# A change to a kernel

A Trainium2 kernel in raw Bass for eight cores. Each change is traced through the code before it is run; then its result is given, and at the end why.

## The inputs

From the reference program:

~~~python
kernel_name = 'mk_seq_postln_d1_jaxref_2048_784d1f'
def setup_inputs(seed: int = 0):
    np.random.seed(seed)
    _w = jnp.asarray
    def _L0_attn_setup():
        import jax, jax.numpy as jnp
        import numpy as np
        NUM_HEADS = 16
        HEAD_DIM = 128
        key = jax.random.key(seed)
        x = jax.random.normal(key, (2, 2048, 2048), dtype=jnp.float32)
        return {'x': x}
    _L0_attn_in = _L0_attn_setup()
    def _L0_ffn_setup():
        import jax, jax.numpy as jnp
        import numpy as np
        from jax import lax
        H = 2048
        I = 1408
        E = 16
        TOP_K = 6
        IS = 2 * I
        def _swiglu(x, w13_, w2_):
            gu = x @ w13_.T
            g, u = jnp.split(gu, 2, axis=-1)
            return jax.nn.silu(g) * u @ w2_.T
        key = jax.random.key(seed)
        ks = jax.random.split(key, 6)
        return {'hidden_states': jax.random.normal(ks[0], (1, 2048, H), jnp.float32), 'gate_w': jax.random.normal(ks[1], (E, H), jnp.float32) * 0.02, 'w13': jax.random.normal(ks[2], (E, 2 * I, H), jnp.float32) * 0.02, 'w2': jax.random.normal(ks[3], (E, H, I), jnp.float32) * 0.02, 'sw13': jax.random.normal(ks[4], (2 * IS, H), jnp.float32) * 0.02, 'sw2': jax.random.normal(ks[5], (H, IS), jnp.float32) * 0.02}
    _L0_ffn_in = _L0_ffn_setup()
    _d = {
        "L0_attn_x": _L0_attn_in["x"],
        "L0_ffn_gate_w": _L0_ffn_in["gate_w"],
        "L0_ffn_w13": _L0_ffn_in["w13"],
        "L0_ffn_w2": _L0_ffn_in["w2"],
        "L0_ffn_sw13": _L0_ffn_in["sw13"],
        "L0_ffn_sw2": _L0_ffn_in["sw2"],
    }
    _x0 = _d["L0_attn_x"]
    _d["L0_attn_x"] = jax.random.normal(jax.random.fold_in(jax.random.key(seed), 1), (4, 2048, 2048), dtype=_x0.dtype)
    del _x0
    return _d
~~~

## The kernel

This version passes the check below. Parts that the changes do not touch are left out, as marked.

~~~python
import numpy as np
import ml_dtypes
import concourse.bass as bass
import concourse.mybir as mybir
from concourse import bacc
from concourse.bass_utils import run_bass_kernel_spmd
F32 = mybir.dt.float32
BF16 = mybir.dt.bfloat16
I32 = mybir.dt.int32
I16 = mybir.dt.int16
U32 = mybir.dt.uint32
U8 = mybir.dt.uint8
AF = mybir.ActivationFunctionType
ALU = mybir.AluOpType
AX = mybir.AxisListType
B = 4
L = 2048
H = 2048
NH = 16
NT = 8
NE = 16
IC = 11
SCALE = 1.0 / float(np.sqrt(128.0))
CBIG = 1.0e30
CAP = 1024
TORD = [0, 4, 1, 5, 2, 6, 3, 7]
N_LIST = [16, 14, 12, 10, 8, 6, 4, 2]
SEQ = [0, 7, 1, 6, 2, 5, 3, 4]
STEPS = 8 * NH
JORD = [x for i in range(11) for x in (i, 11 + i)]
SJORD = [x for i in range(22) for x in (i, 22 + i)]
def build_program(nc):
    d_xmy = nc.dram_tensor("xmy", [1024, H], F32, kind="ExternalInput").ap()
    d_xkv = nc.dram_tensor("xkv", [L, H], F32, kind="ExternalInput").ap()
    d_w13 = nc.dram_tensor("w13t", [NE, 22, 128, 2048], F32, kind="ExternalInput").ap()
    d_sw13 = nc.dram_tensor("sw13t", [44, 128, 2048], F32, kind="ExternalInput").ap()
    d_w2 = nc.dram_tensor("w2t", [NE, 2, IC, 128, 1024], F32, kind="ExternalInput").ap()
    d_sw2 = nc.dram_tensor("sw2t", [4, IC, 128, 1024], F32, kind="ExternalInput").ap()
    d_gw = nc.dram_tensor("gwt", [16, 128, 16], F32, kind="ExternalInput").ap()
    d_id = nc.dram_tensor("identb", [128, 128], BF16, kind="ExternalInput").ap()
    d_mask = nc.dram_tensor("maskb", [128, 256], BF16, kind="ExternalInput").ap()
    d_one = nc.dram_tensor("onesb", [128, 128], BF16, kind="ExternalInput").ap()
    d_lts = nc.dram_tensor("ltsm", [128, 128], BF16, kind="ExternalInput").ap()
    d_gcon = nc.dram_tensor("gcon", [128, 48], F32, kind="ExternalInput").ap()
    d_tokid = nc.dram_tensor("tokid", [128, 8], I32, kind="ExternalInput").ap()
    d_out = nc.dram_tensor("out", [1024, H], F32, kind="ExternalOutput").ap()
    d_x1 = nc.dram_tensor("x1rows", [1024, H], BF16, kind="Internal").ap()
    d_list = nc.dram_tensor("toklist", [128 * 128, 1], I32, kind="Internal").ap()
    d_ybase = nc.dram_tensor("ybase", [128, NE * 32], F32, kind="ExternalInput").ap()
    d_y = nc.dram_tensor("yrows", [2 * CAP, H], BF16, kind="Internal").ap()
    d_yaddr = nc.dram_tensor("yaddr", [1, NE * 32], I32, kind="Internal").ap()
    y_bytes = d_y.bitcast(U8).rearrange("r c -> (r c)")
    from contextlib import ExitStack
    with ExitStack() as ctx:
        def sb(name, cols, dt):
            return ctx.enter_context(nc.sbuf_tensor(name, [128, cols], dt))
        def sem(name):
            return ctx.enter_context(nc.semaphore(name))
        stream = sb("stream", NT * H, F32)
        xt = sb("xt", NT * H, BF16)
        arena = sb("arena", 29696, BF16)
        wbufs = [sb(f"wb{i}", 4096, BF16) for i in range(3)]
        wsbufs = [sb(f"ws{i}", IC * 512, BF16) for i in range(2)]
        idb = sb("idb", 128, BF16)
        oneb = sb("oneb", 128, BF16)
        ltsb = sb("ltsb", 128, BF16)
        maskb = sb("maskb_sb", 256, BF16)
        sgs = [sb("sg0", 512, F32), sb("sg1", 512, F32)]
        comb = sb("comb", NT * 16, F32)
        cidx = sb("cidx", NT * 16, I32)
        tlist = sb("tlist", 128, I32)
        ridx = sb("ridx", NT * 6, I32)
# ... lines 73 to 76 left out
        ps_big = ctx.enter_context(nc.psum_tensor("pb_big", [128, 2048], F32))
        ps_small = ctx.enter_context(nc.psum_tensor("pb_small", [128, 1024], F32))
        pbth = [ctx.enter_context(nc.psum_tensor(f"pbt{i}", [128, 1024], BF16)) for i in "AB"]
        pbs = [ps_big[:, 512 * i:512 * i + 512] for i in range(4)]
        pbs += [ps_small[:, 512 * i:512 * i + 512] for i in range(2)]
        pb4, pb5 = pbs[4], pbs[5]
        s_xin = [sem(f"s_xin{i}") for i in range(NT)]
        s_const = sem("s_const")
        s_constc = sem("s_constc")
        s_kv = [sem(f"s_kv{i}") for i in range(3)]
        s_kt = [sem(f"s_kt{i}") for i in range(2)]
        s_w13 = [sem(f"s_w13{i}") for i in "abc"]
        s_w2 = [sem(f"s_w2{i}") for i in "ab"]
        s_out = sem("s_out")
        s_qk = sem("s_qk")
# ... lines 92 to 117 left out
        s_m1u = sem("s_m1u")
        s_silu = sem("s_silu")
        s_mul = sem("s_mul")
        s_m2 = sem("s_m2")
        s_m2ev = [sem("s_m2ev0"), sem("s_m2ev1")]
        s_y = [sem(f"s_y{i}") for i in range(8)]
        s_cb = [sem(f"s_cb{i}") for i in range(3)]
        s_cbz = sem("s_cbz")
        s_addr = sem("s_addr")
        s_yz = sem("s_yz")
        s_addrd = sem("s_addrd")
        s_comb = sem("s_comb")
        def ar(off, n):
            return arena[:, off:off + n]
        VB = [xt[:, 2048 * i:2048 * i + 2048] for i in range(3)]
        KTB = [xt[:, 6144 + 2048 * i:8192 + 2048 * i] for i in range(2)]
        IDT, ONE = idb[:], oneb[:]
        def s_psum(i):
            return ps_big if i % 2 == 0 else ps_small
        def p_buf(i):
            if i % 2 == 0:
                return xt[:, 10240 + 2048 * (i // 2 % 2):12288 + 2048 * (i // 2 % 2)]
            return xt[:, 14336 + 1024 * (i // 2 % 2):15360 + 1024 * (i // 2 % 2)]
        def pt_buf(i):
            r = i // 2 % 3
            return ar(2048 * r, 2048) if i % 2 == 0 else ar(6144 + 1024 * r, 1024)
        def pt_use(i):
            return 16 * (i // 6 + 1)
        def o_psum(i):
            return pbth[i % 2][:].bitcast(F32)[:, 0:128]
        def junk(n):
            return ar(16384, H) if n == 0 else ar(0, H)
        XR0, YP0, CB0, H0 = 0, 8192, 12288, 18432
        GWS = ar(H0 + 11008, 256)
        def scratch(off, cols):
            return ar(H0 + 4096 + 2 * off, 2 * cols).bitcast(F32)
        def st_tile(tt):
            return stream[:, tt * H:(tt + 1) * H]
        def x1r(tt):
            return ar(tt * H, H)
        def xrow(t):
            return ar(XR0 + (t % 4) * H, H)
        def yslot(i):
            return ar(YP0 + i * 512, 512)
        def cbuf(t):
            return ar(CB0 + (t % 3) * H, H)
        def hcol(k, half):
            return ar(H0 + k * 1024 + half * 512, 512)
        def m1_no(e, k):
            return 22 + e * 11 + k
        def m2_no(e, g, i):
            return 64 + e * 32 + g * 8 + i
        def xr_use(e, t):
            return 2 * e + t // 4 + 1
        def cb_use(e, t):
            return (8 * e + t) // 3 + 1
        def cslot(e, t):
            return (8 * e + t) % 3
        with nc.Block() as block:
            @block.sync
            def _(E):
                for dst, src in ((IDT, d_id), (maskb[:], d_mask), (ONE, d_one), (ltsb[:], d_lts),
                                 (gcon[:], d_gcon), (tokid[:], d_tokid), (scratch(2440, 512), d_ybase)):
                    E.dma_start(out=dst, in_=src).then_inc(s_const, 16)
                def turn_keys(h):
                    E.wait_ge(s_kv[h % 3], 16 * (h // 3 + 1))
                    if h >= 2:
                        E.wait_ge(s_qk, 8 * (h - 1))
                    E.dma_start_transpose(out=KTB[h % 2].rearrange("p (k r) -> p k r", r=128), in_=VB[h % 3]
                                          ).then_inc(s_kt[h % 2], 16)
# ... lines 188 to 197 left out
                                          in_=p_buf(i)[:, 0:ncols]).then_inc(s_pt[i % 6], 16)
                E.wait_ge(s_fill, 1)
                for a in range(2 * CAP // 128):
                    E.dma_start(out=d_y[a * 128:(a + 1) * 128, :], in_=ar(H0, H)).then_inc(s_yz, 16)
                E.dma_start(out=d_list.rearrange("(p c) o -> p (c o)", p=128), in_=tlist[:]
                            ).then_inc(s_filled, 16)
                for idx, tt in enumerate(SEQ):
# ... lines 205 to 215 left out
                for e in range(NE):
                    if e > 1:
                        E.wait_ge(s_comb, 8 * (e - 1))
                    for g in range(4):
                        n0 = e * 32 + g * 8
# ... lines 221 to 223 left out
                        for i in range(8):
                            n = m2_no(e, g, i)
                            rows = y_bytes[bass.ds(at[i], 128 * 2 * H)].rearrange("(p c) -> p c", p=128)
                            E.wait_ge(s_m2ev[n % 2], n // 2 + 1)
                            E.dma_start(out=rows[:, 0:1024], in_=yslot(i).bitcast(U8),
                                        bounds_check="skip_entire_dma").then_inc(s_y[i], 16)
                        for r in regs:
                            E.free_register(r)
# ... lines 232 to 237 left out
            def _(E):
                def load_v(h):
                    E.dma_start(
                        out=VB[h % 3].rearrange("p (kt d) -> p kt d", kt=16),
                        in_=d_xkv[:, h * 128:(h + 1) * 128].rearrange("(kt p) d -> p kt d", p=128)
                    ).then_inc(s_kv[h % 3], 16)
                def load_w13(j):
                    if j >= 22 + NE * 11:
                        return
                    if j >= 3:
                        E.wait_ge(s_m1u, j - 2)
                    if j < 22:
                        src = d_sw13[2 * j:2 * j + 2]
                    else:
                        e, k = divmod(j - 22, 11)
                        src = d_w13[e, 2 * k:2 * k + 2]
                    E.dma_start(out=wbufs[j % 3][:].rearrange("p (g c) -> p g c", g=2),
                                in_=src.rearrange("g p c -> p g c")).then_inc(s_w13[j % 3], 16)
                def load_w2(wj):
                    if wj >= 8 + NE * 4:
                        return
                    if wj >= 2:
                        E.wait_ge(s_m2, 8 * (wj - 1))
                    if wj < 8:
                        q, hb = divmod(wj, 2)
                        src = d_sw2[q]
                    else:
                        e, r = divmod(wj - 8, 4)
                        hh, hb = divmod(r, 2)
                        src = d_w2[e, hh]
                    E.dma_start(out=wsbufs[wj % 2][:].rearrange("p (i c) -> p i c", i=IC),
                                in_=src[:, :, hb * 512:(hb + 1) * 512].rearrange("i p c -> p i c")
                                ).then_inc(s_w2[wj % 2], 16)
                def fetch_rows(e, t):
                    if e >= NE:
                        return
                    if t >= 4:
                        E.wait_ge(s_tr[1], 8 * e + t - 3)
                    elif e > 0:
                        E.wait_ge(s_tr[1], 8 * e + t - 3)
                    E.indirect_dma_start(
                        out=xrow(t), out_offset=None, in_=d_x1,
                        in_offset=bass.IndirectOffsetOnAxis(
                            ap=tlist[:, e * 8 + t:e * 8 + t + 1].bitcast(U32), axis=0),
                        bounds_check=last_row, oob_is_err=False).then_inc(s_xr[t % 4], 16)
                def fetch_y(e, t):
                    if e < 0:
                        return
                    if t == 0:
                        for i in range(8):
                            E.wait_ge(s_y[i], 16 * 4 * (e + 1))
                    if 8 * e + t >= 3:
                        E.wait_ge(s_comb, 8 * e + t - 2)
                    E.indirect_dma_start(
                        out=ar(CB0 + cslot(e, t) * H, H), out_offset=None, in_=d_y,
                        in_offset=bass.IndirectOffsetOnAxis(
                            ap=cidx[:, t * 16 + e:t * 16 + e + 1].bitcast(U32), axis=0),
                        bounds_check=last_y, oob_is_err=False).then_inc(s_cb[cslot(e, t)], 16)
# ... lines 296 to 303 left out
                for h in range(NH):
                    if h + 3 < NH:
                        E.wait_ge(s_pv, 8 * (h + 1))
                        load_v(h + 3)
                    if h in (1, 2, 4):
                        load_w13({1: 0, 2: 1, 4: 2}[h])
                    elif h in (3, 6):
                        load_w2({3: 0, 6: 1}[h])
                for j in range(11):
                    load_w13(j + 3)
                    if j == 2:
                        E.wait_ge(s_idx, 1)
                        E.wait_ge(s_filled, 16)
                    if j >= 3:
                        for n in range(6 * (j - 3), 6 * (j - 2)):
                            tt, r = divmod(n, 6)
                            E.indirect_dma_start(
                                out=d_list, out_offset=bass.IndirectOffsetOnAxis(
                                    ap=ridx[:, n:n + 1].bitcast(U32), axis=0),
                                in_=tokid[:, tt:tt + 1], in_offset=None,
                                bounds_check=last_id, oob_is_err=False).then_inc(s_ids, 16)
                for wj in range(4):
                    load_w2(wj + 2)
                for j in range(11, 22):
                    load_w13(j + 3)
                    if j == 13:
                        E.wait_ge(s_list, 16)
                        E.wait_ge(s_x1, 16 * NT)
                        for t in range(4):
                            fetch_rows(0, t)
                for wj in range(4, 8):
                    load_w2(wj + 2)
                    if wj == 4:
                        for t in range(4, 8):
                            fetch_rows(0, t)
                E.wait_ge(s_cbz, 1)
                for e in range(NE):
                    for k in range(11):
                        load_w13(m1_no(e, k) + 3)
                        if k == 1:
                            for t in range(3):
                                fetch_y(e - 1, t)
                        elif 4 <= k <= 8:
                            fetch_y(e - 1, k - 1)
                        if k in (2, 3, 9, 10):
                            fetch_rows(e + 1, {2: 0, 3: 1, 9: 2, 10: 3}[k])
                    for g in range(4):
                        load_w2(8 + e * 4 + g + 2)
                        if g == 0:
                            for t in range(4, 8):
                                fetch_rows(e + 1, t)
                for t in range(8):
                    fetch_y(NE - 1, t)
            @block.tensor
            def _(E):
                def scores(i):
                    h, idx = divmod(i, 8)
                    N = N_LIST[SEQ[idx]]
                    ncols = N * 128
# ... lines 363 to 373 left out
                def values(i):
                    h, idx = divmod(i, 8)
                    N = N_LIST[SEQ[idx]]
# ... lines 377 to 402 left out
                def positions():
                    mask = ar(H0 + 10752, 128)
                    E.wait_ge(s_msk, 1)
                    E.matmul(pb5[:, 0:128], ltsb[:], mask, start=True, stop=False, skip_group_check=True)
                    for t in range(NT):
                        for t2 in range(t + 1, NT):
                            E.matmul(pb5[:, t2 * 16:(t2 + 1) * 16], ONE, mask[:, t * 16:(t + 1) * 16],
                                     start=False, stop=False, skip_group_check=True)
                    for t in range(NT):
                        ins = E.matmul(pb5[:, 128:144], ONE, mask[:, t * 16:(t + 1) * 16],
                                       start=False, stop=(t == NT - 1), skip_group_check=True)
                    ins.then_inc(s_pos, 1)
                def m1(j, widths):
                    wbuf = wbufs[j % 3]
                    E.wait_ge(s_w13[j % 3], 16 * (j // 3 + 1))
                    for part, (free, done) in enumerate(((s_silu, s_m1g), (s_mul, s_m1u))):
                        if j > 0:
                            E.wait_ge(free, j)
                        for hc in range(16):
                            for half in range(2):
                                dst = pbs[2 * part + half][:, 0:512]
                                rhs = xt[:, hc * 1024 + half * 512: hc * 1024 + (half + 1) * 512]
                                if widths is not None:
                                    dst = dst.shape_from_register(widths[half])
                                    rhs = rhs.shape_from_register(widths[half])
                                ins = E.matmul(dst, wbuf[:, part * 2048 + hc * 128: part * 2048 + (hc + 1) * 128],
                                               rhs, start=(hc == 0), stop=(hc == 15), skip_group_check=True)
                        ins.then_inc(done, 1)
                def m2(n, wj, t, width):
                    if n > 1:
                        E.wait_ge(s_m2ev[n % 2], n // 2)
                    dst = pbs[4 + n % 2][:, 0:512]
                    if width is not None:
                        dst = dst.shape_from_register(width)
                    for ici in range(IC):
                        rhs = wsbufs[wj % 2][:, ici * 512:(ici + 1) * 512]
                        if width is not None:
                            rhs = rhs.shape_from_register(width)
                        ins = E.matmul(dst, ar(H0 + ici * 1024 + t * 128, 128), rhs,
                                       start=(ici == 0), stop=(ici == IC - 1), skip_group_check=True)
                    ins.then_inc(s_m2, 1)
                def turn_rows(e, t):
                    if e >= NE:
                        return
                    E.wait_ge(s_xr[t % 4], 16 * xr_use(e, t))
                    for b in range(2):
                        if 8 * e + t > 0:
                            E.wait_ge(s_trev[b], 8 * e + t)
                        for q in range(8):
                            hc = 8 * b + q
                            ins = E.transpose(pbth[b][:, q * 128:(q + 1) * 128],
                                              xrow(t)[:, hc * 128:(hc + 1) * 128], IDT)
                        ins.then_inc(s_tr[b], 1)
                def shared_m2(ihalf):
                    E.wait_ge(s_mul, 11 * (ihalf + 1))
                    if ihalf == 0:
                        E.wait_ge(s_idx, 1)
                    for wj in range(4 * ihalf, 4 * ihalf + 4):
                        E.wait_ge(s_w2[wj % 2], 16 * (wj // 2 + 1))
                        for tt in range(NT):
                            m2(wj * 8 + tt, wj, tt, None)
                        if wj == 4:
                            for t in range(4):
                                turn_rows(0, t)
                        elif wj == 5:
                            for t in range(4, 8):
                                turn_rows(0, t)
                m1(0, None)
                positions()
                for j in range(1, 11):
                    m1(j, None)
                shared_m2(0)
                for j in range(11, 22):
                    m1(j, None)
                shared_m2(1)
                shapes = [E.shape_register(i) for i in range(20)]
# ... lines 479 to 481 left out
                for e in range(NE):
# ... lines 483 to 489 left out
                    for k in range(11):
                        m1(m1_no(e, k), mine[0:2])
                    E.wait_ge(s_mul, m1_no(e, 11))
                    for g in range(4):
                        wj = 8 + e * 4 + g
                        E.wait_ge(s_w2[wj % 2], 16 * (wj // 2 + 1))
                        for i, t in enumerate(TORD):
                            m2(m2_no(e, g, i), wj, t, mine[2 + i])
                        if g < 2:
                            for t in range(4 * g, 4 * g + 4):
                                turn_rows(e + 1, t)
            @block.vector
            def _(E):
                E.memset(tlist[:], 4095)
                E.memset(ar(H0, H), 0.0)
                E.drain().then_inc(s_fill, 1)
                def peak(i):
                    ncols = N_LIST[SEQ[i % 8]] * 128
                    E.wait_ge(s_qk, i + 1)
                    E.reduce_max(stv[:, i % 8:i % 8 + 1], s_psum(i)[:, 0:ncols], axis=AX.X, negate=True)
                def total(j):
                    E.reciprocal(stv[:, 24 + j % 8:25 + j % 8], stv[:, 16 + j % 8:17 + j % 8])
                def add_out(j):
                    h, idx = divmod(j, 8)
                    s = SEQ[idx]
                    if h == 0:
                        E.wait_ge(s_xin[s], 16)
                    E.wait_ge(s_pv, j + 1)
                    dst = stream[:, s * H + h * 128: s * H + (h + 1) * 128]
                    E.scalar_tensor_tensor(out=dst, in0=o_psum(j), scalar=stv[:, 24 + j % 8:25 + j % 8],
                                           in1=dst, op0=ALU.mult, op1=ALU.add).then_inc(s_pvev, 1)
                for i in range(STEPS + 5):
                    if i < STEPS:
# ... lines 523 to 527 left out
                    if i < STEPS:
                        E.tensor_scalar(stv[:, 8 + i % 8:9 + i % 8], stv[:, i % 8:i % 8 + 1], SCALE, None,
                                        op0=ALU.mult).then_inc(s_max, 1)
                    if i >= 5:
                        add_out(i - 5)
                def ln_sums(n, g):
                    for idx in range(4 * g, 4 * g + 4):
                        E.reduce_sum(stv[:, 32 + idx:33 + idx], st_tile(SEQ[idx]), axis=AX.X)
# ... lines 536 to 566 left out
                for g in range(2):
                    ln_stats(0, g)
                    for idx in range(4 * g, 4 * g + 4):
                        tt = SEQ[idx]
                        E.tensor_scalar(x1r(tt), st_tile(tt), stv[:, 48 + idx:49 + idx], stv[:, 72 + idx:73 + idx],
                                        op0=ALU.subtract, op1=ALU.mult).then_inc(s_cast, 1)
                def te(ap):
                    return ap.rearrange("p (t e) -> p t e", e=16)
                def over_e(ap):
                    return ap.unsqueeze(2).to_broadcast([128, 8, 16])
                def over_t(ap):
                    return ap.unsqueeze(1).to_broadcast([128, 8, 16])
                lg, ex, mk, cc = (scratch(128 * i, 128) for i in range(4))
# ... lines 580 to 621 left out
                def place():
                    E.wait_ge(s_pos, 1)
                    E.drain()
                    E.tensor_scalar(ridx[:, 0:16], pb5[:, 128:144], 0.5, 0.25, op0=ALU.mult, op1=ALU.add)
                    E.tensor_copy(pos, pb5[:, 0:128])
                    E.drain()
                    E.tensor_copy(na, ridx[:, 0:16])
                    E.drain()
                    E.tensor_tensor(nb, pb5[:, 128:144], na, op=ALU.subtract)
                    E.tensor_scalar(nd, na, -1.0, 512.0, op0=ALU.mult, op1=ALU.add)
                    E.tensor_tensor(te(ge), te(pos), over_t(na), op=ALU.is_ge)
                    E.drain()
                    E.tensor_tensor(te(ge), te(ge), over_t(nd), op=ALU.mult)
                    E.drain()
                    E.tensor_add(cp, pos, ge)
                    E.drain()
                    E.tensor_copy(cpi, cp)
                    E.tensor_tensor(te(cp), te(cp), over_t(gcon[:, 16:32]), op=ALU.add)
                    E.tensor_scalar(ge, mk, -32768.0, 32768.0, op0=ALU.mult, op1=ALU.add)
                    E.drain()
                    E.tensor_add(cidx[:], cp, ge)
                    E.tensor_scalar(pos.bitcast(I32), cpi, 127, 7, op0=ALU.bitwise_and,
                                    op1=ALU.logical_shift_left)
                    E.drain()
                    E.tensor_scalar(cpi, cpi, 7, None, op0=ALU.logical_shift_right)
                    E.drain()
                    E.tensor_tensor(cp, pos.bitcast(I32), cpi, op=ALU.add)
                    E.drain()
                    E.tensor_tensor(te(cp), te(cp), over_t(gcon[:, 32:48]), op=ALU.add)
                    E.drain()
                    E.tensor_tensor(
                        prod.rearrange("p (t r e) -> p t r e", t=8, r=6),
                        hot.rearrange("p (t r e) -> p t r e", t=8, r=6),
                        te(cp).unsqueeze(2).to_broadcast([128, 8, 6, 16]), op=ALU.mult)
                    E.drain()
                    E.reduce_sum(pos[:, 0:48], prod.rearrange("p (a e) -> p a e", e=16), axis=AX.X)
                    E.drain()
                    E.tensor_copy(ridx[:], pos[:, 0:48])
                    nview = nreg[:].rearrange("p (e i) -> p i e", i=10)
                    for half, cnt in ((0, na), (1, nb)):
                        E.tensor_scalar(nview[:, half, :], cnt, 1.0, None, op0=ALU.max)
                    for i, t in enumerate(TORD):
                        E.tensor_scalar(ge[:, i * 16:(i + 1) * 16], (na, nb)[t // 4], 128.0 * (t % 4), 511.0,
                                        op0=ALU.is_gt, op1=ALU.mult)
                    E.drain()
                    E.tensor_scalar(nview[:, 2:10, :], ge.rearrange("p (i e) -> p i e", e=16), 1.0, None, op0=ALU.add)
                    E.drain().then_inc(s_idx, 1)
                    E.tensor_scalar(ge, ge, 0.0, float(1 << 28), op0=ALU.is_equal, op1=ALU.mult)
                    E.drain()
                    E.tensor_tensor(
                        prod[:, 0:512].bitcast(I32).rearrange("p (e g i) -> p e g i", g=4, i=8),
                        scratch(2440, 512).rearrange("p (e g i) -> p e g i", g=4, i=8),
                        ge.rearrange("p (i e) -> p e i", e=16).unsqueeze(2).to_broadcast([128, 16, 4, 8]), op=ALU.add)
                    E.drain().then_inc(s_addr, 1)
                def mul(j):
                    k = j if j < 11 else (j - 11) % 11
                    E.wait_ge(s_m1u, j + 1)
                    E.wait_ge(s_silu, j + 1)
                    for half in range(2):
                        ins = E.tensor_mul(hcol(k, half), sgs[half][:], pbs[2 + half][:, 0:512])
                    ins.then_inc(s_mul, 1)
                def shared_ev(wj):
                    q, hb = divmod(wj, 2)
                    for tt in range(NT):
                        n = wj * 8 + tt
                        c0 = tt * H + (q % 2) * 1024 + hb * 512
                        dst = stream[:, c0:c0 + 512]
                        E.wait_ge(s_m2, n + 1)
                        E.scalar_tensor_tensor(out=dst, in0=pbs[4 + n % 2][:, 0:512], scalar=1.0, in1=dst,
                                               op0=ALU.mult, op1=ALU.add).then_inc(s_m2ev[n % 2], 1)
                def turned(e, t):
                    if e >= NE:
                        return
                    E.wait_ge(s_tr[0], 8 * e + t + 1)
                    E.tensor_copy(xt[:].rearrange("p (hc c) -> p hc c", hc=16)[:, 0:8, t * 128:(t + 1) * 128],
                                  pbth[0][:].rearrange("p (a b) -> p a b", a=8)).then_inc(s_trev[0], 1)
                def combine(e, t):
                    if e < 0:
                        return
                    E.wait_ge(s_cb[cslot(e, t)], 16 * cb_use(e, t))
                    E.scalar_tensor_tensor(out=st_tile(t), in0=ar(CB0 + cslot(e, t) * H, H),
                                           scalar=comb[:, t * 16 + e:t * 16 + e + 1], in1=st_tile(t),
                                           op0=ALU.mult, op1=ALU.add).then_inc(s_comb, 1)
                E.wait_ge(s_ln, NT)
                choose()
                E.wait_ge(s_yz, 16 * (2 * CAP // 128))
                mul(0)
                place()
# ... lines 710 to 715 left out
                E.wait_ge(s_x1, 16 * NT)
                E.memset(ar(CB0, 3 * H), 0.0).then_inc(s_cbz, 1)
                for j in range(11, 22):
                    mul(j)
                for wj in range(4, 8):
                    shared_ev(wj)
                    if wj in (4, 5):
                        for t in range(4 * (wj - 4), 4 * (wj - 4) + 4):
                            turned(0, t)
                E.drain()
                for e in range(NE):
                    for k in range(11):
                        mul(m1_no(e, k))
                        if 3 <= k:
                            combine(e - 1, k - 3)
                    for g in range(4):
                        for i in range(0, 8, 2):
                            n = m2_no(e, g, i)
                            E.wait_ge(s_m2, n + 1)
                            if e * 4 + g > 0:
                                E.wait_ge(s_y[i], 16 * (e * 4 + g))
                            E.tensor_copy(yslot(i), pb4[:, 0:512]).then_inc(s_m2ev[0], 1)
                        if g < 2:
                            for t in range(4 * g, 4 * g + 4):
                                turned(e + 1, t)
                for t in range(8):
                    combine(NE - 1, t)
                E.drain()
                ln_sums(1, 0)
                ln_sums(1, 1)
                for g in range(2):
                    ln_stats(1, g)
                    for idx in range(4 * g, 4 * g + 4):
                        tt = SEQ[idx]
                        E.tensor_scalar(st_tile(tt), st_tile(tt), stv[:, 48 + idx:49 + idx], stv[:, 72 + idx:73 + idx],
                                        op0=ALU.subtract, op1=ALU.mult).then_inc(s_ln, 1)
            @block.scalar
            def _(E):
# ... lines 754 to 763 left out
                def ln_squares(n):
                    for idx, tt in enumerate(SEQ):
                        if n == 0:
                            E.wait_ge(s_pvev, 8 * (NH - 1) + idx + 1)
                        else:
                            E.wait_ge(s_comb, 8 * (NE - 1) + tt + 1)
                        if idx > 0:
                            E.wait_ge(s_sq, NT * n + idx)
                        E.activation(junk(n), st_tile(tt), AF.Square, accum_out=stv[:, 40 + idx:41 + idx]
                                     ).then_inc(s_sq, 1)
                def ln_std(n, g):
                    E.wait_ge(s_var, 2 * n + g + 1)
                    E.activation(stv[:, 88 + 4 * g:92 + 4 * g], stv[:, 56 + 4 * g:60 + 4 * g], AF.Sqrt
                                 ).then_inc(s_std, 1)
# ... lines 778 to 786 left out
                def silu(j):
                    E.wait_ge(s_m1g, j + 1)
                    if j > 0:
                        E.wait_ge(s_mul, j)
                    for half in range(2):
                        ins = E.activation(sgs[half][:], pbs[half][:, 0:512], AF.Silu)
                    ins.then_inc(s_silu, 1)
                def turned(e, t):
                    if e >= NE:
                        return
                    E.wait_ge(s_tr[1], 8 * e + t + 1)
                    E.activation(xt[:].rearrange("p (hc c) -> p hc c", hc=16)[:, 8:16, t * 128:(t + 1) * 128],
                                 pbth[1][:].rearrange("p (a b) -> p a b", a=8), AF.Copy).then_inc(s_trev[1], 1)
                for j in range(22):
                    silu(j)
                for t in range(8):
                    turned(0, t)
                for e in range(NE):
                    for k in range(11):
                        silu(m1_no(e, k))
                    for g in range(4):
                        for i in range(1, 8, 2):
                            n = m2_no(e, g, i)
                            E.wait_ge(s_m2, n + 1)
                            if e * 4 + g > 0:
                                E.wait_ge(s_y[i], 16 * (e * 4 + g))
                            E.activation(yslot(i), pb5[:, 0:512], AF.Copy).then_inc(s_m2ev[1], 1)
                        if g < 2:
                            for t in range(4 * g, 4 * g + 4):
                                turned(e + 1, t)
                ln_squares(1)
                ln_std(1, 0)
                ln_std(1, 1)
    return nc
def _host_prep(L0_ffn_gate_w, L0_ffn_w13, L0_ffn_w2, L0_ffn_sw13, L0_ffn_sw2):
    gw = np.asarray(L0_ffn_gate_w, dtype=np.float32)
    w13 = np.asarray(L0_ffn_w13, dtype=np.float32)
    w2 = np.asarray(L0_ffn_w2, dtype=np.float32)
    sw13 = np.asarray(L0_ffn_sw13, dtype=np.float32)
    sw2 = np.asarray(L0_ffn_sw2, dtype=np.float32)
    w13t = w13.reshape(16, 22, 128, 16, 128).transpose(0, 1, 4, 3, 2).reshape(16, 22, 128, 2048)
    w13t = np.ascontiguousarray(w13t[:, JORD])
    sw13t = sw13.reshape(44, 128, 16, 128).transpose(0, 3, 2, 1).reshape(44, 128, 2048)
    sw13t = np.ascontiguousarray(sw13t[SJORD])
    w2t = np.ascontiguousarray(
        w2.transpose(0, 2, 1).reshape(16, 11, 128, 2, 1024).transpose(0, 3, 1, 2, 4))
    sw2t = np.ascontiguousarray(
        sw2.T.reshape(2, 11, 128, 2, 1024).transpose(0, 3, 1, 2, 4).reshape(4, 11, 128, 1024))
    gwt = np.ascontiguousarray(gw.T.reshape(16, 128, 16))
    identb = np.eye(128, dtype=ml_dtypes.bfloat16)
    dd = np.arange(128)[:, None]
    kl = np.arange(128)[None, :]
    onesb = np.ones((128, 128), dtype=ml_dtypes.bfloat16)
    masks = np.zeros((2, 128, 256), dtype=np.float32)
    masks[1, :, 0:128] = -CBIG
    masks[:, :, 128:256] = -CBIG * (kl > dd)
# ... lines 843 to 852 left out
def _row_tiles(role):
    return [(N_LIST[s] - 1 - role) for s in range(8)]
# ... lines 855 to 892 left out
~~~

## The check

Each version is built for the chip and then run in the instruction-level simulator with its race detector on. The run must end, and the outputs must be finite and agree with the reference within bounds. A version can fail by a data race, a semaphore race, a deadlock, NaN or inf, wrong values, a read of memory that it has not written, or a refusal by the build. The simulator fills memory that was never written with NaN and refuses most reads of bytes that still belong to an earlier tile. The race detector takes semaphore waits and drains, with what follows from them, as order. Queue order serves between TensorE's matmuls and transposes, except in the row-tile case below; on another engine it does not order a compute instruction's write after an earlier compute instruction's read, whatever the distance. It also counts as data races, when nothing orders them, two engines on one PSUM bank and 32-partition quadrant, reads included; two matmuls from different row tiles of one tiling mode into one bank and quadrant; and two Pool instructions in which different Q7 cores both read or both write the same 16 partitions, the cores being counted from each operand's start partition. A wait on an engine's compute instruction covers its earlier compute instructions. Most reads of SBUF or PSUM bytes last written under another tensor's name are refused, padding included.

## Change 1, to the kernel above

~~~diff
--- before.py
+++ after.py
@@ -32,10 +32,10 @@
 def build_program(nc):
     d_xmy = nc.dram_tensor("xmy", [1024, H], F32, kind="ExternalInput").ap()
     d_xkv = nc.dram_tensor("xkv", [L, H], F32, kind="ExternalInput").ap()
-    d_w13 = nc.dram_tensor("w13t", [NE, 22, 128, 2048], F32, kind="ExternalInput").ap()
-    d_sw13 = nc.dram_tensor("sw13t", [44, 128, 2048], F32, kind="ExternalInput").ap()
-    d_w2 = nc.dram_tensor("w2t", [NE, 2, IC, 128, 1024], F32, kind="ExternalInput").ap()
-    d_sw2 = nc.dram_tensor("sw2t", [4, IC, 128, 1024], F32, kind="ExternalInput").ap()
+    d_w13 = nc.dram_tensor("w13t", [NE, 11, 128, 4096], F32, kind="ExternalInput").ap()
+    d_sw13 = nc.dram_tensor("sw13t", [22, 128, 4096], F32, kind="ExternalInput").ap()
+    d_w2 = nc.dram_tensor("w2t", [NE, 4, 128, IC * 512], F32, kind="ExternalInput").ap()
+    d_sw2 = nc.dram_tensor("sw2t", [8, 128, IC * 512], F32, kind="ExternalInput").ap()
     d_gw = nc.dram_tensor("gwt", [16, 128, 16], F32, kind="ExternalInput").ap()
     d_id = nc.dram_tensor("identb", [128, 128], BF16, kind="ExternalInput").ap()
     d_mask = nc.dram_tensor("maskb", [128, 256], BF16, kind="ExternalInput").ap()
@@ -58,8 +58,8 @@
             return ctx.enter_context(nc.semaphore(name))
         stream = sb("stream", NT * H, F32)
         xt = sb("xt", NT * H, BF16)
-        arena = sb("arena", 29696, BF16)
-        wbufs = [sb(f"wb{i}", 4096, BF16) for i in range(3)]
+        arena = sb("arena", 25600, BF16)
+        wbufs = [sb(f"wb{i}", 4096, BF16) for i in range(4)]
         wsbufs = [sb(f"ws{i}", IC * 512, BF16) for i in range(2)]
         idb = sb("idb", 128, BF16)
         oneb = sb("oneb", 128, BF16)
@@ -85,7 +85,7 @@
         s_constc = sem("s_constc")
         s_kv = [sem(f"s_kv{i}") for i in range(3)]
         s_kt = [sem(f"s_kt{i}") for i in range(2)]
-        s_w13 = [sem(f"s_w13{i}") for i in "abc"]
+        s_w13 = [sem(f"s_w13{i}") for i in "abcd"]
         s_w2 = [sem(f"s_w2{i}") for i in "ab"]
         s_out = sem("s_out")
         s_qk = sem("s_qk")
@@ -147,7 +147,8 @@
             return pbth[i % 2][:].bitcast(F32)[:, 0:128]
         def junk(n):
             return ar(16384, H) if n == 0 else ar(0, H)
-        XR0, YP0, CB0, H0 = 0, 8192, 12288, 18432
+        XR0, CB0, H0 = 0, 8192, 14336
+        ZERO = ar(H0 + 10080, 512)
         GWS = ar(H0 + 11008, 256)
         def scratch(off, cols):
             return ar(H0 + 4096 + 2 * off, 2 * cols).bitcast(F32)
@@ -158,13 +159,17 @@
         def xrow(t):
             return ar(XR0 + (t % 4) * H, H)
         def yslot(i):
-            return ar(YP0 + i * 512, 512)
+            return ar(CB0 + i * 512, 512)
         def cbuf(t):
             return ar(CB0 + (t % 3) * H, H)
         def hcol(k, half):
             return ar(H0 + k * 1024 + half * 512, 512)
         def m1_no(e, k):
             return 22 + e * 11 + k
+        def m2_bank(n):
+            return pbs[n % 6][:, 0:512]
+        def turn_after(g, i):
+            return 3 * g + i if i < 3 and 3 * g + i < 8 else None
         def m2_no(e, g, i):
             return 64 + e * 32 + g * 8 + i
         def xr_use(e, t):
@@ -198,7 +203,8 @@
                                           in_=p_buf(i)[:, 0:ncols]).then_inc(s_pt[i % 6], 16)
                 E.wait_ge(s_fill, 1)
                 for a in range(2 * CAP // 128):
-                    E.dma_start(out=d_y[a * 128:(a + 1) * 128, :], in_=ar(H0, H)).then_inc(s_yz, 16)
+                    E.dma_start(out=d_y[a * 128:(a + 1) * 128, :].rearrange("p (k c) -> p k c", c=512),
+                                in_=ZERO.unsqueeze(1).to_broadcast([128, 4, 512])).then_inc(s_yz, 16)
                 E.dma_start(out=d_list.rearrange("(p c) o -> p (c o)", p=128), in_=tlist[:]
                             ).then_inc(s_filled, 16)
                 for idx, tt in enumerate(SEQ):
@@ -244,30 +250,17 @@
                 def load_w13(j):
                     if j >= 22 + NE * 11:
                         return
-                    if j >= 3:
-                        E.wait_ge(s_m1u, j - 2)
-                    if j < 22:
-                        src = d_sw13[2 * j:2 * j + 2]
-                    else:
-                        e, k = divmod(j - 22, 11)
-                        src = d_w13[e, 2 * k:2 * k + 2]
-                    E.dma_start(out=wbufs[j % 3][:].rearrange("p (g c) -> p g c", g=2),
-                                in_=src.rearrange("g p c -> p g c")).then_inc(s_w13[j % 3], 16)
+                    if j >= 4:
+                        E.wait_ge(s_m1u, j - 3)
+                    src = d_sw13[j] if j < 22 else d_w13[(j - 22) // 11, (j - 22) % 11]
+                    E.dma_start(out=wbufs[j % 4][:], in_=src).then_inc(s_w13[j % 4], 16)
                 def load_w2(wj):
                     if wj >= 8 + NE * 4:
                         return
                     if wj >= 2:
                         E.wait_ge(s_m2, 8 * (wj - 1))
-                    if wj < 8:
-                        q, hb = divmod(wj, 2)
-                        src = d_sw2[q]
-                    else:
-                        e, r = divmod(wj - 8, 4)
-                        hh, hb = divmod(r, 2)
-                        src = d_w2[e, hh]
-                    E.dma_start(out=wsbufs[wj % 2][:].rearrange("p (i c) -> p i c", i=IC),
-                                in_=src[:, :, hb * 512:(hb + 1) * 512].rearrange("i p c -> p i c")
-                                ).then_inc(s_w2[wj % 2], 16)
+                    src = d_sw2[wj] if wj < 8 else d_w2[(wj - 8) // 4, (wj - 8) % 4]
+                    E.dma_start(out=wsbufs[wj % 2][:], in_=src).then_inc(s_w2[wj % 2], 16)
                 def fetch_rows(e, t):
                     if e >= NE:
                         return
@@ -305,12 +298,12 @@
                     if h + 3 < NH:
                         E.wait_ge(s_pv, 8 * (h + 1))
                         load_v(h + 3)
-                    if h in (1, 2, 4):
-                        load_w13({1: 0, 2: 1, 4: 2}[h])
+                    if h in (1, 2, 4, 8):
+                        load_w13({1: 0, 2: 1, 4: 2, 8: 3}[h])
                     elif h in (3, 6):
                         load_w2({3: 0, 6: 1}[h])
                 for j in range(11):
-                    load_w13(j + 3)
+                    load_w13(j + 4)
                     if j == 2:
                         E.wait_ge(s_idx, 1)
                         E.wait_ge(s_filled, 16)
@@ -325,21 +318,21 @@
                 for wj in range(4):
                     load_w2(wj + 2)
                 for j in range(11, 22):
-                    load_w13(j + 3)
+                    load_w13(j + 4)
                     if j == 13:
                         E.wait_ge(s_list, 16)
                         E.wait_ge(s_x1, 16 * NT)
                         for t in range(4):
                             fetch_rows(0, t)
                 for wj in range(4, 8):
+                    if wj < 6:
+                        for t in ((4, 5, 6), (7,))[wj - 4]:
+                            fetch_rows(0, t)
                     load_w2(wj + 2)
-                    if wj == 4:
-                        for t in range(4, 8):
-                            fetch_rows(0, t)
                 E.wait_ge(s_cbz, 1)
                 for e in range(NE):
                     for k in range(11):
-                        load_w13(m1_no(e, k) + 3)
+                        load_w13(m1_no(e, k) + 4)
                         if k == 1:
                             for t in range(3):
                                 fetch_y(e - 1, t)
@@ -348,10 +341,10 @@
                         if k in (2, 3, 9, 10):
                             fetch_rows(e + 1, {2: 0, 3: 1, 9: 2, 10: 3}[k])
                     for g in range(4):
+                        if g < 2:
+                            for t in ((4, 5, 6), (7,))[g]:
+                                fetch_rows(e + 1, t)
                         load_w2(8 + e * 4 + g + 2)
-                        if g == 0:
-                            for t in range(4, 8):
-                                fetch_rows(e + 1, t)
                 for t in range(8):
                     fetch_y(NE - 1, t)
             @block.tensor
@@ -413,8 +406,8 @@
                                        start=False, stop=(t == NT - 1), skip_group_check=True)
                     ins.then_inc(s_pos, 1)
                 def m1(j, widths):
-                    wbuf = wbufs[j % 3]
-                    E.wait_ge(s_w13[j % 3], 16 * (j // 3 + 1))
+                    wbuf = wbufs[j % 4]
+                    E.wait_ge(s_w13[j % 4], 16 * (j // 4 + 1))
                     for part, (free, done) in enumerate(((s_silu, s_m1g), (s_mul, s_m1u))):
                         if j > 0:
                             E.wait_ge(free, j)
@@ -429,9 +422,9 @@
                                                rhs, start=(hc == 0), stop=(hc == 15), skip_group_check=True)
                         ins.then_inc(done, 1)
                 def m2(n, wj, t, width):
-                    if n > 1:
-                        E.wait_ge(s_m2ev[n % 2], n // 2)
-                    dst = pbs[4 + n % 2][:, 0:512]
+                    if n >= 6:
+                        E.wait_ge(s_m2ev[n % 2], n // 2 - 2)
+                    dst = m2_bank(n)
                     if width is not None:
                         dst = dst.shape_from_register(width)
                     for ici in range(IC):
@@ -461,12 +454,10 @@
                         E.wait_ge(s_w2[wj % 2], 16 * (wj // 2 + 1))
                         for tt in range(NT):
                             m2(wj * 8 + tt, wj, tt, None)
-                        if wj == 4:
-                            for t in range(4):
-                                turn_rows(0, t)
-                        elif wj == 5:
-                            for t in range(4, 8):
-                                turn_rows(0, t)
+                            if wj >= 4 and turn_after(wj - 4, tt) is not None:
+                                turn_rows(0, turn_after(wj - 4, tt))
+                    for b in range(2):
+                        E.wait_ge(s_m2ev[b], 16 * (ihalf + 1))
                 m1(0, None)
                 positions()
                 for j in range(1, 11):
@@ -495,13 +486,14 @@
                         E.wait_ge(s_w2[wj % 2], 16 * (wj // 2 + 1))
                         for i, t in enumerate(TORD):
                             m2(m2_no(e, g, i), wj, t, mine[2 + i])
-                        if g < 2:
-                            for t in range(4 * g, 4 * g + 4):
-                                turn_rows(e + 1, t)
+                            if turn_after(g, i) is not None:
+                                turn_rows(e + 1, turn_after(g, i))
+                    for b in range(2):
+                        E.wait_ge(s_m2ev[b], 32 + 16 * (e + 1))
             @block.vector
             def _(E):
                 E.memset(tlist[:], 4095)
-                E.memset(ar(H0, H), 0.0)
+                E.memset(ZERO, 0.0)
                 E.drain().then_inc(s_fill, 1)
                 def peak(i):
                     ncols = N_LIST[SEQ[i % 8]] * 128
@@ -622,8 +614,11 @@
                 def place():
                     E.wait_ge(s_pos, 1)
                     E.drain()
-                    E.tensor_scalar(ridx[:, 0:16], pb5[:, 128:144], 0.5, 0.25, op0=ALU.mult, op1=ALU.add)
+                    E.tensor_scalar(ridx[:, 0:16], pb5[:, 128:144], 255.0, None, op0=ALU.add)
                     E.tensor_copy(pos, pb5[:, 0:128])
+                    E.drain()
+                    E.tensor_scalar(ridx[:, 0:16], ridx[:, 0:16], 8, 7, op0=ALU.logical_shift_right,
+                                    op1=ALU.logical_shift_left)
                     E.drain()
                     E.tensor_copy(na, ridx[:, 0:16])
                     E.drain()
@@ -687,8 +682,10 @@
                         c0 = tt * H + (q % 2) * 1024 + hb * 512
                         dst = stream[:, c0:c0 + 512]
                         E.wait_ge(s_m2, n + 1)
-                        E.scalar_tensor_tensor(out=dst, in0=pbs[4 + n % 2][:, 0:512], scalar=1.0, in1=dst,
+                        E.scalar_tensor_tensor(out=dst, in0=m2_bank(n), scalar=1.0, in1=dst,
                                                op0=ALU.mult, op1=ALU.add).then_inc(s_m2ev[n % 2], 1)
+                        if wj >= 4 and turn_after(wj - 4, tt) is not None:
+                            turned(0, turn_after(wj - 4, tt))
                 def turned(e, t):
                     if e >= NE:
                         return
@@ -719,25 +716,24 @@
                     mul(j)
                 for wj in range(4, 8):
                     shared_ev(wj)
-                    if wj in (4, 5):
-                        for t in range(4 * (wj - 4), 4 * (wj - 4) + 4):
-                            turned(0, t)
                 E.drain()
                 for e in range(NE):
                     for k in range(11):
                         mul(m1_no(e, k))
                         if 3 <= k:
                             combine(e - 1, k - 3)
+                    if e > 0:
+                        E.wait_ge(s_comb, 8 * e)
                     for g in range(4):
-                        for i in range(0, 8, 2):
+                        for i in range(8):
                             n = m2_no(e, g, i)
-                            E.wait_ge(s_m2, n + 1)
-                            if e * 4 + g > 0:
-                                E.wait_ge(s_y[i], 16 * (e * 4 + g))
-                            E.tensor_copy(yslot(i), pb4[:, 0:512]).then_inc(s_m2ev[0], 1)
-                        if g < 2:
-                            for t in range(4 * g, 4 * g + 4):
-                                turned(e + 1, t)
+                            if n % 2 == 0:
+                                E.wait_ge(s_m2, n + 1)
+                                if e * 4 + g > 0:
+                                    E.wait_ge(s_y[i], 16 * (e * 4 + g))
+                                E.tensor_copy(yslot(i), m2_bank(n)).then_inc(s_m2ev[0], 1)
+                            if turn_after(g, i) is not None:
+                                turned(e + 1, turn_after(g, i))
                 for t in range(8):
                     combine(NE - 1, t)
                 E.drain()
@@ -804,16 +800,19 @@
                 for e in range(NE):
                     for k in range(11):
                         silu(m1_no(e, k))
+                    E.wait_ge(s_cbz, 1)
+                    if e > 0:
+                        E.wait_ge(s_comb, 8 * e)
                     for g in range(4):
-                        for i in range(1, 8, 2):
+                        for i in range(8):
                             n = m2_no(e, g, i)
-                            E.wait_ge(s_m2, n + 1)
-                            if e * 4 + g > 0:
-                                E.wait_ge(s_y[i], 16 * (e * 4 + g))
-                            E.activation(yslot(i), pb5[:, 0:512], AF.Copy).then_inc(s_m2ev[1], 1)
-                        if g < 2:
-                            for t in range(4 * g, 4 * g + 4):
-                                turned(e + 1, t)
+                            if n % 2 == 1:
+                                E.wait_ge(s_m2, n + 1)
+                                if e * 4 + g > 0:
+                                    E.wait_ge(s_y[i], 16 * (e * 4 + g))
+                                E.activation(yslot(i), m2_bank(n), AF.Copy).then_inc(s_m2ev[1], 1)
+                            if turn_after(g, i) is not None:
+                                turned(e + 1, turn_after(g, i))
                 ln_squares(1)
                 ln_std(1, 0)
                 ln_std(1, 1)
@@ -825,13 +824,15 @@
     sw13 = np.asarray(L0_ffn_sw13, dtype=np.float32)
     sw2 = np.asarray(L0_ffn_sw2, dtype=np.float32)
     w13t = w13.reshape(16, 22, 128, 16, 128).transpose(0, 1, 4, 3, 2).reshape(16, 22, 128, 2048)
-    w13t = np.ascontiguousarray(w13t[:, JORD])
+    w13t = np.ascontiguousarray(
+        w13t[:, JORD].reshape(16, 11, 2, 128, 2048).transpose(0, 1, 3, 2, 4).reshape(16, 11, 128, 4096))
     sw13t = sw13.reshape(44, 128, 16, 128).transpose(0, 3, 2, 1).reshape(44, 128, 2048)
-    sw13t = np.ascontiguousarray(sw13t[SJORD])
+    sw13t = np.ascontiguousarray(
+        sw13t[SJORD].reshape(22, 2, 128, 2048).transpose(0, 2, 1, 3).reshape(22, 128, 4096))
     w2t = np.ascontiguousarray(
-        w2.transpose(0, 2, 1).reshape(16, 11, 128, 2, 1024).transpose(0, 3, 1, 2, 4))
+        w2.transpose(0, 2, 1).reshape(16, 11, 128, 4, 512).transpose(0, 3, 2, 1, 4).reshape(16, 4, 128, 5632))
     sw2t = np.ascontiguousarray(
-        sw2.T.reshape(2, 11, 128, 2, 1024).transpose(0, 3, 1, 2, 4).reshape(4, 11, 128, 1024))
+        sw2.T.reshape(2, 11, 128, 4, 512).transpose(0, 3, 2, 1, 4).reshape(8, 128, 5632))
     gwt = np.ascontiguousarray(gw.T.reshape(16, 128, 16))
     identb = np.eye(128, dtype=ml_dtypes.bfloat16)
     dd = np.arange(128)[:, None]
~~~

### Trace

1. The diff, hunk by hunk.
- Weight tensors `d_w13`, `d_sw13`, `d_w2`, `d_sw2` get load-ordered shapes; `_host_prep` matches.
- `arena` shrinks from 29696 to 25600 columns; `wbufs` and `s_w13` go from 3 to 4.
- `XR0, CB0, H0 = 0, 8192, 14336`; `YP0` goes, `yslot` moves onto `CB0`, and `ZERO` is new at `H0 + 10080`.
- `m2_bank` (`n % 6`) and `turn_after` are new; the `d_y` fill reads `ZERO` by broadcast.
- Pool: prefetch distance 4, fetches of rows 4 to 7 split and moved before `load_w2`.
- TensorE: six banks for `m2`, transposes interleaved, waits on `s_m2ev` after each phase.
- VectorE and ScalarE: evacuation by `m2_bank`, new `s_comb` and `s_cbz` waits, interleaved `turned`; `place` rounds by shifts.

2. Space and weight layout. The arena loses 8192 bytes per partition and `wb3` adds 8192, so the sum is unchanged. `CB0 + 3*2048 = 14336 = H0`, and `H0 + 11*1024 = 25600`, the end of the arena. In `w2t`, reshape `(16, 11, 128, 4, 512)` then `(0, 3, 2, 1, 4)` gives [expert, quarter, p, ici, c]; quarter = 2*hh+hb, the old order. `sw2t` index is 4*ihalf+quarter, the old wj. In `w13t` the pair axis moves behind p, so gate is columns 0–2047 and up 2048–4095, as `m1` reads. The loads cast fp32 to bf16 and stay on Pool, where the Trainium skill's DMA page requires a cast.

3. Weight ring of four. Load j waits `s_m1u >= j - 3`, so m1 j-4 has finished. j=4 needs 1; j=25 needs 22; the last, j=197, needs 194. `m1` waits `16 * (j // 4 + 1)`: 16 for j=3, 32 for j=4. The loads are 0–3 in attention, 4–14, 15–25, then `m1_no(e, k) + 4`. Each index occurs once.

4. Does a six-bank `m2` overwrite an unread bank? n=6 waits `s_m2ev[0] >= 1`, the evacuation of n=0. n=7 waits `s_m2ev[1] >= 1`, n=1. n=8 waits 2, covering n=2; n=575 waits 285, covering n=569. Banks 0–3 belonged to m1: `s_mul` at 11 or 22, or `m1_no(e, 11)`, shows they were read, since each mul follows its silu. On return to m1, both parities are awaited at 16, 32, then 32+16*(e+1), exactly the counts produced. Bank 5 held positions; `s_idx` follows `place`'s reads. This closes on the counts.

5. Do the interleaved transposes jam? `turn_after` gives t=0,1,2 in g=0, 3,4,5 in g=1, 6,7 in g=2. Pool at g=0 fetches 4,5,6, waiting for turns 0,1,2, then loads wj=8+4e+2, needed only at g=2. At g=1 it fetches 7 after turn 3, which needs wj=8+4e+1, already loaded at the previous g=3. For the shared half the same holds: wj 4 and 5 were loaded by `for wj in range(4)`. VectorE and ScalarE run `turned` in the same order as the transposes, so no cycle forms.

6. Can `yslot`, now within `CB0` columns 8192–12288, meet the gather buffers? Both evacuators wait `s_comb >= 8 * e`, so the earlier gathers are consumed; at e=0 ScalarE waits `s_cbz` and VectorE issued the memset and later a drain. `fetch_y(e, 0)` waits every `s_y[i] >= 64*(e+1)`, so the stores have read all slots. Gather t=3 waits one combine. A skipped gather row keeps a finite y value and has zero weight by the existing scheme; no NaN source appears.

7. Rounding in `place`. Count C gives `((C + 255) >> 8) << 7`: C=0 gives 0, 1 gives 128, 300 gives 256, 1024 gives 512. For C=100, nb is -28, clamped to 1 for the width, and its tile flags are off. Drains separate each dependent operation, and the shifts run on int32 input and output. Positions at or above na move by 512-na, as before. Full-bank evacuation reads columns already written by the shared phase.

8. `ZERO` spans 24416–24928. The ybase scratch is `H0+8976` to `H0+10000`, mask begins at `H0+10752`, and `GWS` at `H0+11008`. `s_yz` is still awaited before `mul(0)`, and hcol(9) and (10) come later. Other scratch names inside the gap belong to left-out lines and are not judged.

9. What else lies at the new `H0`? `x1r(tt)` is `ar(tt * H, H)`, so `x1r(7)` is 14336–16384. `hcol(0)` is 14336–15360 and `hcol(1)` is 15360–16384. Before, `H0` was 18432 and x1r ended below it. Now `mul(0)` and `mul(1)` write the row tile that `E.tensor_scalar(x1r(tt), ...)` made for the `d_x1` rows. `junk(0)` at 16384–18432 also becomes hcol(2) and (3), but its Square writes precede `s_ln`.

10. Is the store of `x1r(7)` finished before `mul(0)`? VectorE runs `E.wait_ge(s_ln, NT)`, `choose()`, the `s_yz` wait, `mul(0)`, `place()`. The printed `E.wait_ge(s_x1, 16 * NT)` comes only afterwards, before `E.memset(ar(CB0, 3 * H), 0.0)`. In the old layout that memset covered x1r(6) and x1r(7), so that wait stood ahead of the first overwrite of x1r by VectorE. The diff moves the overwrite earlier without moving the wait. `mul(0)` waits `s_m1u` and `s_silu`; these follow m1(0), which consumes transposed rows. That may order the transposes that fill `xt`, but the printed lines do not show that it orders the separate store's reading. The Trainium skill's DMA page states that only the full semaphore count means that all data landed, and that placing two DMAs on the same queue is no substitute for the wait.

11. Could an unseen line order it? The sync lines that issue the stores and transposes, the bodies before m1(0), and most of `choose` are left out. If `xt` were filled from `d_x1`, `s_x1` would be inherited. The separate later `s_x1` waits on VectorE and Pool point the other way, though they could be redundant.

12. Weighing. The rings, banks, gather slots and rounding close on their counts. The one unclosed access is `mul(0)` writing `hcol(0)` over `x1r(7)` while the row store into `d_x1` may still read it, with `s_x1` awaited only afterwards. The forecast is a data race there, moderated by the left-out lines that could supply an earlier order.

Verdict before the run: it fails with a data race (chance of passing: 44 in 100).

### Result

The version passed the check. It also gave the right result on a Trainium2 chip.

## Why change 1 passed

A near version failed with a data race:

~~~text
RaceCondition: Single-core race (core 0)
WRITE(arena) without proper synchronization with prior op READ(arena) which is DVE instruction #860, but this WRITE is only synchronized with DVE instructions through #859.
[cut]
~~~

From that version to this one:

~~~diff
--- before.py
+++ after.py
@@ -723,4 +723,6 @@
                         if 3 <= k:
                             combine(e - 1, k - 3)
+                    if e > 0:
+                        E.wait_ge(s_comb, 8 * e)
                     for g in range(4):
                         for i in range(8):
~~~

Moving `yslot` to `ar(CB0 + i * 512, 512)` puts output staging over the gather buffers that `combine` reads. At e=1 the last combine, of tile 7 of expert 0, uses slot 7 % 3 = 1, columns 2048 to 4095 from `CB0`, which yslots 4 to 7 cover. At e=2 it uses slot 0, under yslots 0 to 3.

For VectorE's first copy of an expert, into yslot 0, the wait on `s_m2` does not cover that read. The matmul waits for `s_mul`, whose last increment comes from `mul(m1_no(e, 10))`, issued just before `combine(e - 1, 7)`. That copy is therefore ordered after the multiply only, and at e=2 it overwrites columns that the combine reads. From i=2 on, the matmul also follows a transpose that waits through `s_trev[0]` for `turned(e + 1, 0)`, issued after the combine, so the e=1 copies into yslots 4 and 6 are already ordered. `E.wait_ge(s_comb, 8 * e)` adds the combine: 8 per expert, so 8 at e=1 and 120 at e=15. ScalarE has the same wait.

The near version lacked it on VectorE. Its message says the WRITE is synchronized with DVE only through #859, while #860 reads `arena`; likely #859 is that last multiply, #860 the combine and the write a `tensor_copy` into a yslot. The deciding rule is the check's: outside TensorE, queue order does not order a compute instruction's write after an earlier compute instruction's read. Whether the missing wait would harm a chip is not run; this version gave the right result on one.

The trace in hindsight. Step 10 went wrong: "The diff moves the overwrite earlier without moving the wait." The overlap of `hcol(0)` with `x1r(7)` is real, but a missing direct wait on `s_x1` was treated as a missing order. Indirect order was raised and then discounted in step 11, because the later `s_x1` waits "point the other way"; a later wait proves nothing about earlier order.

The printed `mul(0)` waits for `s_m1u`, hence for `m1(0, None)`, whose `rhs` reads all 1024 columns of every `xt` chunk. All eight row tiles were thus turned first, so an inherited order was plausible, and the suspicion should have stayed open and ranked low. The run shows that the check found no race there; the exact edge is not printed.

Step 6 closed the real risk with the right line, but did not say why VectorE must wait on its own combine. Step 9's claim that the `junk(0)` writes precede `s_ln` rests on no printed line. The other counts hold on recount.

To carry over. When staging is moved onto a buffer that the same engine reads just before, check whether the write's waits reach that last read or only the instruction ahead of it. Before calling a moved overwrite a race, follow its waits back through their producers, and do not take a later explicit wait as proof of missing order.
